# Output projection moved from fp32 matmuls to a three-pass float32r high/low split, with a reordered closing pipeline over ScalarE, VectorE, TensorE and the DMA queue

A Trainium2 kernel in raw Bass, reviewed for correctness before it was run.

## The reference

~~~python
import numpy as np
import jax
import jax.numpy as jnp
def _softmax(x, axis=-1):
    return jax.nn.softmax(x, axis=axis)
def _gelu(x):
    return jax.nn.gelu(x, approximate=True)
def _silu(x):
    return jax.nn.silu(x)
def _sigmoid(x):
    return jax.nn.sigmoid(x)
def _layernorm(x, axis=-1, eps=1e-5):
    m = jnp.mean(x, axis=axis, keepdims=True)
    v = jnp.var(x, axis=axis, keepdims=True)
    return (x - m) / jnp.sqrt(v + eps)
def _scatter_add(tgt, idx, src, axis=0):
    return tgt.at[idx].add(src)
def _segment_sum(src, seg, n):
    return jax.ops.segment_sum(src, seg, n)
kernel_name = 'mk_conv_preact_d1_conv_nhwc512_8095c8'
def setup_inputs(seed: int = 0):
    np.random.seed(seed)
    _w = jnp.asarray
    def _rec_inputs():
        import jax
        import jax.numpy as jnp
        _gk = jax.random.key(seed)
        x = -0.0005963 + 1.001 * jax.random.normal(jax.random.fold_in(_gk, 1), (2, 64, 48, 512), jnp.float32)
        return x
    x = _rec_inputs()
    def _L0_conv_setup():
        import jax, jax.numpy as jnp
        import numpy as np
        EMBED_DIM = 512
        N_HEADS = 8
        HEAD_DIM = EMBED_DIM // N_HEADS
        MAX_H = 64
        MAX_W = 48
        B, H, W = (2, 64, 48)
        def _rel_bias(rel_row_tab, rel_col_tab, height, width):
            row_idx = jnp.repeat(jnp.arange(height), width)
            col_idx = jnp.tile(jnp.arange(width), height)
            rel_row = jnp.clip(row_idx[:, None] - row_idx[None, :] + MAX_H - 1, 0, 2 * MAX_H - 2)
            rel_col = jnp.clip(col_idx[:, None] - col_idx[None, :] + MAX_W - 1, 0, 2 * MAX_W - 2)
            bias = rel_row_tab[rel_row] + rel_col_tab[rel_col]
            return jnp.transpose(bias, (2, 0, 1))
        key = jax.random.key(seed)
        k1, k2, k3, k4, k5 = jax.random.split(key, 5)
        x = jax.random.normal(k1, (B, H, W, EMBED_DIM), dtype=jnp.float32)
        w_qkv = jax.random.normal(k2, (EMBED_DIM, 3 * EMBED_DIM), dtype=jnp.float32) * EMBED_DIM ** (-0.5)
        w_out = jax.random.normal(k3, (EMBED_DIM, EMBED_DIM), dtype=jnp.float32) * EMBED_DIM ** (-0.5)
        rel_row_tab = jax.random.normal(k4, (2 * MAX_H - 1, N_HEADS), dtype=jnp.float32) * 0.02
        rel_col_tab = jax.random.normal(k5, (2 * MAX_W - 1, N_HEADS), dtype=jnp.float32) * 0.02
        return {'x': x, 'w_qkv': w_qkv, 'w_out': w_out, 'rel_row_tab': rel_row_tab, 'rel_col_tab': rel_col_tab}
    _L0_conv_all = _L0_conv_setup()
    _L0_conv_in = {k: v for k, v in _L0_conv_all.items() if k in ('w_qkv', 'w_out', 'rel_row_tab', 'rel_col_tab', )}
    del _L0_conv_all
    return {
        "x": x,
        "L0_conv_w_qkv": _L0_conv_in["w_qkv"],
        "L0_conv_w_out": _L0_conv_in["w_out"],
        "L0_conv_rel_row_tab": _L0_conv_in["rel_row_tab"],
        "L0_conv_rel_col_tab": _L0_conv_in["rel_col_tab"],
    }
def reference(x, L0_conv_w_qkv, L0_conv_w_out, L0_conv_rel_row_tab, L0_conv_rel_col_tab):
    import jax
    import jax.numpy as jnp
    def _L0_conv_ref(x, w_qkv, w_out, rel_row_tab, rel_col_tab):
        import jax, jax.numpy as jnp
        import numpy as np
        EMBED_DIM = 512
        N_HEADS = 8
        HEAD_DIM = EMBED_DIM // N_HEADS
        MAX_H = 64
        MAX_W = 48
        B, H, W = (2, 64, 48)
        def _rel_bias(rel_row_tab, rel_col_tab, height, width):
            row_idx = jnp.repeat(jnp.arange(height), width)
            col_idx = jnp.tile(jnp.arange(width), height)
            rel_row = jnp.clip(row_idx[:, None] - row_idx[None, :] + MAX_H - 1, 0, 2 * MAX_H - 2)
            rel_col = jnp.clip(col_idx[:, None] - col_idx[None, :] + MAX_W - 1, 0, 2 * MAX_W - 2)
            bias = rel_row_tab[rel_row] + rel_col_tab[rel_col]
            return jnp.transpose(bias, (2, 0, 1))
        b, h, w, d = x.shape
        s = h * w
        x_flat = x.reshape(b, s, d)
        qkv = x_flat @ w_qkv
        qkv = qkv.reshape(b, s, 3, N_HEADS, HEAD_DIM)
        qkv = jnp.transpose(qkv, (2, 0, 3, 1, 4))
        q, k, v = (qkv[0], qkv[1], qkv[2])
        scale = HEAD_DIM ** (-0.5)
        attn = jnp.einsum('bhqd,bhkd->bhqk', q, k) * scale
        attn = attn + _rel_bias(rel_row_tab, rel_col_tab, h, w)[None]
        attn = jax.nn.softmax(attn, axis=-1)
        out = jnp.einsum('bhqk,bhkd->bhqd', attn, v)
        out = jnp.transpose(out, (0, 2, 1, 3)).reshape(b, s, d)
        out = out @ w_out
        return out.reshape(b, h, w, d)
    def _gn(v, G=32, eps=1e-5):
        B_, H_, W_, C_ = v.shape
        g = v.reshape(B_, H_, W_, G, C_ // G)
        m = jnp.mean(g, axis=(1, 2, 4), keepdims=True)
        s = jnp.var(g, axis=(1, 2, 4), keepdims=True)
        return ((g - m) / jnp.sqrt(s + eps)).reshape(v.shape)
    def _ln_c(v, eps=1e-6):
        m = jnp.mean(v, axis=-1, keepdims=True)
        s = jnp.var(v, axis=-1, keepdims=True)
        return (v - m) / jnp.sqrt(s + eps)
    def _ln_t(v, eps=1e-5):
        m = jnp.mean(v, axis=-1, keepdims=True)
        s = jnp.var(v, axis=-1, keepdims=True)
        return (v - m) / jnp.sqrt(s + eps)
    def _to_tokens(v):
        B_, H_, W_, C_ = v.shape
        return v.reshape(B_, H_ * W_, C_)
    def _from_tokens(t, like):
        return t.reshape(like.shape)
    x = x + _L0_conv_ref(_gn(x), L0_conv_w_qkv, L0_conv_w_out, L0_conv_rel_row_tab, L0_conv_rel_col_tab)
    return x
_drawn_inputs = setup_inputs
def setup_inputs(seed=0):
    import zlib
    import numpy as np
    out = dict(_drawn_inputs(seed))
    spreads = {}
    factors = {'L0_conv_rel_row_tab': 64.0, 'L0_conv_rel_col_tab': 64.0}
    for name, (base, spread) in spreads.items():
        noise = np.random.default_rng([zlib.crc32(name.encode()), seed]).standard_normal(out[name].shape)
        drawn = base * np.exp(spread * noise) if base else spread * noise
        out[name] = jnp.asarray(drawn.astype(out[name].dtype))
    for name, factor in factors.items():
        out[name] = (out[name] * factor).astype(out[name].dtype)
    return out
~~~

## The kernel before

This version passed the check below.

Parts that the change does not touch are left out, as marked.

~~~python
from contextlib import ExitStack
import concourse.bass as bass
import numpy as np
from concourse import mybir
F32 = mybir.dt.float32
F32R = mybir.dt.float32r
BF16 = mybir.dt.bfloat16
ALU = mybir.AluOpType
ACT = mybir.ActivationFunctionType
AX_X = mybir.AxisListType.X
B, IMG_H, IMG_W, C = 2, 64, 48, 512
HEADS, D = 8, 64
S = IMG_H * IMG_W
NIT = B * HEADS
CB = 16
NCB = IMG_W // CB
TR = 128 // CB
NA = IMG_H // TR
KU = S // NCB
GT = 4
GQ = GT * 128
NG = S // GQ
NU = GT * NCB
NP = S // 256
UR = 2 * IMG_H - TR
QB = 16
NQB = GQ // (QB * CB)
WR = 2 * IMG_H - QB
ND = 2 * NCB - 1
MROWS = 1 + 2 * (QB + CB - 1)
KB = D + MROWS
CT = C // 128
TT = 512
NTT = S // TT
NORM_G = 16
EPS = 1e-5
SCALE = D ** -0.5
LOWEST = float(np.finfo(np.float32).min)
NM = 12
UNIT_STEP = [0, 1, 1, 3, 3, 4, 5, 6, 6, 8, 8, 9]
PT = 4
FILLS = [f for s in range(NP) for f in [("S", s)] + [("M", u) for u in range(NU) if UNIT_STEP[u] == s]]
NSLOT = 3
assert len(FILLS) % NSLOT == 0 and NU % NSLOT == 0
HALF_STEP, ADD_STEP, MERGE_STEP, SUM_STEP, INV_STEP, DIAG_STEP, BC_STEP, OUT_STEP = 1, 1, 2, 3, 4, 5, 6, 7
TABLE_STEPS = [3, 4, 5, 6, 7, 8]
BUILDS = {
# ... lines 48 to 54 left out
ROW_BUILDS = [(g, what[1], what[2]) for (g, s), what in BUILDS.items() if what[0] == "R"]
HI_STEP, LO_STEPS = 9, (10, 11)
FIRST_ROWS = (2, 3, 4, 1)
# ... lines 58 to 65 left out
def attention_kernel(nc, xT, w_qkv, w_out, row_win, col_win, row_rows, col_rows, col_less, neg_lo,
                     onehots, ident_in, avg_in, outT):
    with ExitStack() as ctx:
        def sb(name, shape, dt=F32, stack=ctx):
            return stack.enter_context(nc.sbuf_tensor(name, shape, dt))
        def sem(name):
            return ctx.enter_context(nc.semaphore(name))
        q_dram = nc.dram_tensor("q_scratch", [NIT, 2, D, S], F32).ap()
        k_dram = nc.dram_tensor("k_scratch", [NIT, 2, D, S], F32).ap()
        v_dram = nc.dram_tensor("v_scratch", [NIT, S, D], F32).ap()
        o_dram = nc.dram_tensor("o_scratch", [NIT, D, S], F32).ap()
# ... lines 77 to 103 left out
            acc_d = sb("acc_d", [128, 2, GQ], F32, two)
            acc_p = sb("acc_p", [128, 2, GQ], F32, two)
            acc = sb("acc", [128, GQ], F32, two)
            diag = sb("diag", [128, GT, 128], F32, two)
            ident_r = sb("ident_r", [128, 128], F32R, two)
            ones = sb("ones", [128, D], F32, two)
            row_t = sb("row_t", [128, UR], F32, two)
            col_t = sb("col_t", [128, NCB, NCB, CB], F32, two)
            rrow_t = sb("rrow_t", [128, WR], F32, two)
            rcol_t = sb("rcol_t", [128, ND, CB], F32, two)
            rless_t = sb("rless_t", [128, ND, CB], F32, two)
            neg_lo_t = sb("neg_lo_t", [128, 1], F32, two)
            o_sum = sb("o_sum", [D, GQ], F32, two)
            o_out = sb("o_out", [D, GQ], F32, two)
            maxes = sb("maxes", [128, 2, GT, NCB], F32, two)
            neg_max = sb("neg_max", [128, 2, GT], F32R, two)
            inv_t = sb("inv_t", [128, GT], F32, two)
        with ExitStack() as three:
            o_in = sb("o_in", [128, 2, CT, TT], F32, three)
            x_in = sb("x_in", [128, 2, CT, TT], F32, three)
            y_out = sb("y_out", [128, 2, CT, TT], F32, three)
            wo_sb = sb("wo_sb", [128, CT, C], F32, three)
        ps = ctx.enter_context(nc.psum_tensor("ps", [128, 8, 512], F32))
        ps_slot = [ps[:, 2 * i:2 * i + 2, :] for i in range(NSLOT)]
        ps_o = ps[:, 6, :]
        ps_x = ps[:, 7, :]
        x_loaded = [sem(f"x_loaded{i}") for i in range(B * CT)]
        consts_loaded = sem("consts_loaded")
        w_loaded = sem("w_loaded")
        w_hi_done = sem("w_hi_done")
        w_lo_done = sem("w_lo_done")
        stats_own = sem("stats_own")
        stats_step = sem("stats_step")
        group_avg = sem("group_avg")
        root_done = sem("root_done")
        x_normed = sem("x_normed")
        x_hi_done = sem("x_hi_done")
        x_lo_done = sem("x_lo_done")
        proj_done = sem("proj_done")
        hi_done = sem("hi_done")
        lo_done = sem("lo_done")
        v_done = sem("v_done")
        qk_stored = [sem(f"qk_stored{i}") for i in range(4)]
        v_stored = [sem(f"v_stored{i}") for i in range(4)]
# ... lines 148 to 166 left out
        max_ready = sem("max_ready")
        max_row = sem("max_row")
        max_row_set = sem("max_row_set")
        pair_filled = sem("pair_filled")
        exp_done = sem("exp_done")
        pair_used = sem("pair_used")
        dve_added = sem("dve_added")
        pool_added = sem("pool_added")
        acc_merged = sem("acc_merged")
        acc_ready = sem("acc_ready")
        sums_ready = sem("sums_ready")
        inv_ready = sem("inv_ready")
        diag_ready = sem("diag_ready")
        bc_ready = sem("bc_ready")
        o_ready = sem("o_ready")
        half_ready = sem("half_ready")
        o_summed = sem("o_summed")
        o_scaled = sem("o_scaled")
        o_stored = sem("o_stored")
        wo_loaded = sem("wo_loaded")
        in_loaded = [sem("in_loaded0"), sem("in_loaded1")]
        out_proj = sem("out_proj")
        out_added = sem("out_added")
        out_stored = [sem("out_stored0"), sem("out_stored1")]
        PROJ0, LO0, V0, QKST0, VST0, OADD0, OUT0 = 2 * NM, 8, 4, 32, 16, CT * B, 16
        def wait(eng, s, value):
            if not (isinstance(value, int) and value <= 0):
                eng.wait_ge(s, value)
        def over_heads(eng, head):
            head(0, True, False)
            with eng.Fori(1, NIT - 1) as it:
                head(it, False, False)
            head(NIT - 1, False, True)
        def after(it, g):
            return (it, g + 1) if g + 1 < NG else (it + 1, 0)
        def before(it, g):
            return (it, g - 1) if g > 0 else (it - 1, NG - 1)
        def pair_free(eng, it, g, s):
            it, g, s = (it, g, s - PT) if s >= PT else (*before(it, g), s - PT + NP)
            G = it * NG + g
            if isinstance(G, int) and G < 0:
                return
            eng.wait_ge(pair_used, NP * G + s + 1)
            if s % 2 == 0:
                eng.wait_ge(dve_added, (NP // 2 - 1) * G + max(s // 2, 1))
            else:
# ... lines 213 to 215 left out
        def _(sp):
# ... lines 217 to 227 left out
            with sp.Fori(0, NTT) as i:
                for b in range(B):
                    n = 2 * i + b
                    for m in range(8):
                        sp.wait_ge(lo_done, LO0 + 8 * n + m + 1)
                        dram = q_dram if m < 4 else k_dram
                        for hh in range(2):
# ... lines 235 to 239 left out
                    for s in range(4):
                        sp.wait_ge(v_done, V0 + 4 * n + s + 1)
                        sp.dma_start(
                            v_dram[b * HEADS:(b + 1) * HEADS, bass.ds(i * TT + s * 128, 128), :].rearrange(
# ... lines 244 to 246 left out
            for s in range(4):
                sp.wait_ge(qk_stored[s], QKST0 + 32 * 2 * B * NTT)
                sp.wait_ge(v_stored[s], VST0 + 16 * B * NTT)
            sp.wait_ge(proj_done, PROJ0 + NM * B * NTT)
            def load_k(tensor, done, it, c):
                sp.dma_start(tensor[:, c * KU:(c + 1) * KU].bitcast(F32),
                             k_dram[it, :, :, c * KU:(c + 1) * KU].rearrange("l d n -> (l d) n")
# ... lines 254 to 294 left out
            def head(it, first, last):
                for g in range(NG):
                    G = it * NG + g
# ... lines 298 to 329 left out
            sp.wait_ge(o_stored, 16 * NIT * NG)
            sp.dma_start(wo_sb[:], w_out.rearrange("(c p) n -> p c n", p=128)).then_inc(wo_loaded, 16)
            def load_tile(i, b):
                tok = bass.ds(i * TT, TT)
                for c in range(CT):
                    sp.dma_start(o_in[:, b, c, :], o_dram[b * HEADS + 2 * c:b * HEADS + 2 * c + 2, :, tok]
                                 .rearrange("h d n -> (h d) n")).then_inc(in_loaded[b], 16)
                sp.dma_start(x_in[:, b], xT[b, :, tok].rearrange("(c p) n -> p c n", p=128)).then_inc(
                    in_loaded[b], 16)
            load_tile(0, 0)
            load_tile(0, 1)
            def tile_out(i, last):
                for b in range(B):
                    sp.wait_ge(out_added, OADD0 + CT * (B * i + b + 1))
                    sp.dma_start(outT[b, :, bass.ds(i * TT, TT)].rearrange("(c p) n -> p c n", p=128),
                                 y_out[:, b]).then_inc(out_stored[b], 16)
                    if not last:
                        load_tile(i + 1, b)
# ... lines 348 to 350 left out
            for b in range(B):
                sp.wait_ge(out_stored[b], OUT0 + 16 * NTT)
        @block.tensor
        def _(pe):
            pe.wait_ge(consts_loaded, 32)
            for k in range(2):
                pe.wait_ge(stats_step, k + 1)
                nc.tensor.matmul(ps[:, 0, 0:B * CT], avg, stat[:, k, :], start=True, stop=True).then_inc(
                    group_avg, 1)
            pe.wait_ge(w_hi_done, CT)
            pe.wait_ge(w_lo_done, CT)
            pe.wait_ge(stats_step, 3)
            with pe.Fori(0, NTT) as i:
                for b in range(B):
                    n = 2 * i + b
                    pe.wait_ge(x_lo_done, n + 1)
                    for m in range(NM):
                        was = m - 8 if m >= 8 else m + 4
                        of = n if m >= 8 else n - 1
                        if was < 8:
                            pe.wait_ge(lo_done, LO0 + 8 * of + was + 1)
                        else:
                            pe.wait_ge(v_done, V0 + 4 * of + was - 8 + 1)
                        bank = ps[:, (b * NM + m) % 8, :]
                        steps = [(w, x, c) for c in range(CT)
                                 for w, x in ((w_hi, x_hi), (w_hi, x_lo), (w_lo, x_hi))]
                        for k, (w, x, c) in enumerate(steps):
# ... lines 378 to 381 left out
                            mm = nc.tensor.matmul(bank, lhs, rhs, start=(k == 0), stop=(k == len(steps) - 1))
                        mm.then_inc(proj_done, 1)
            pe.wait_ge(lo_done, LO0 + 8 * B * NTT)
            pe.wait_ge(v_done, V0 + 4 * B * NTT)
            pe.wait_ge(ones_set, 1)
            def drained(it, g, fill, has_units):
                back, (kind, n) = user_before(FILLS.index(fill), lambda f: f[0] == "S" or has_units)
                G = it * NG + g - back
# ... lines 390 to 393 left out
            def max_unit(it, g, u, slot):
# ... lines 395 to 399 left out
                for half in range(2):
                    mm = nc.tensor.matmul(
                        ps_slot[slot][:, half, :], q_hi[:, g % 3, t * 128:(t + 1) * 128],
                        k_mov[:, c * KU + half * 512:c * KU + (half + 1) * 512], start=True, stop=True)
                mm.then_inc(unit_filled, 1)
            def max_rows(it, g):
                pe.wait_ge(max_ready, GT * (it * NG + g + 1))
                for t in range(GT):
                    mm = nc.tensor.matmul(
                        ps_x[:, t * 128:(t + 1) * 128],
                        neg_max[:, g % 2, t:t + 1].to_broadcast([128, 128]), ident_r[:],
                        start=True, stop=True)
                mm.then_inc(max_row, 1)
            def score_pair(it, g, s, slot):
                G = it * NG + g
# ... lines 415 to 421 left out
                for h in range(2):
# ... lines 423 to 430 left out
                    mm = nc.tensor.matmul(bank, k_st[:, j * 128:(j + 1) * 128], q_hi[:, g % 3, :],
                                          start=False, stop=True, skip_group_check=True)
                mm.then_inc(pair_filled, 1)
            def products(it, g, s):
                G = it * NG + g
# ... lines 436 to 440 left out
                for h in range(2):
                    mm = nc.tensor.matmul(ps_o[h * D:(h + 1) * D, :], v_sb[:, 2 * s + h, :],
                                          pT[:, s % PT, h, :], start=(s == 0), stop=(s == NP - 1))
                mm.then_inc(pair_used, 1)
            def row_sums(it, g):
                pe.wait_ge(acc_ready, it * NG + g + 1)
                for t in range(GT):
                    mm = nc.tensor.matmul(ps_x[:, t:t + 1], acc[:, t * 128:(t + 1) * 128], ones[:, 0:1],
                                          start=True, stop=True)
                mm.then_inc(sums_ready, 1)
            def broadcast(it, g):
                pe.wait_ge(diag_ready, it * NG + g + 1)
# ... lines 453 to 471 left out
                            if kind == "S" and n == s:
                                drained(it, g, (kind, n), has_units)
                                score_pair(it, g, n, FILLS.index((kind, n)) % NSLOT)
                            elif kind == "M" and UNIT_STEP[n] == s and has_units:
                                drained(it, g, (kind, n), has_units)
                                max_unit(*after(it, g), n, FILLS.index((kind, n)) % NSLOT)
                        if s == 2:
                            products(it, g, 0)
                        if s > 1:
                            products(it, g, s - 1)
                        if s == 0 and not (first and g == 0):
                            products(*before(it, g), NP - 1)
                        if not (first and g == 0):
                            if s == SUM_STEP:
                                row_sums(*before(it, g))
                            if s == BC_STEP:
                                broadcast(*before(it, g))
            over_heads(pe, head)
            products(NIT - 1, NG - 1, NP - 1)
            row_sums(NIT - 1, NG - 1)
            broadcast(NIT - 1, NG - 1)
            pe.wait_ge(wo_loaded, 16)
            pe.wait_ge(o_scaled, NIT * NG)
            with pe.Fori(0, NTT) as i:
                for b in range(B):
                    pe.wait_ge(in_loaded[b], 16 * (CT + 1) * (i + 1))
                    pe.wait_ge(out_added, OADD0 + CT * (B * (i - 1) + b + 1))
                    for m in range(CT):
                        for c in range(CT):
                            mm = nc.tensor.matmul(ps[:, b * CT + m, :], wo_sb[:, c, m * 128:(m + 1) * 128],
                                                  o_in[:, b, c, :], start=(c == 0), stop=(c == CT - 1))
                        mm.then_inc(out_proj, 1)
        @block.scalar
        def _(act):
            for c in range(CT):
                act.wait_ge(w_loaded, 16 * (c + 1))
                nc.scalar.activation(w_hi[:, c, :], w_raw, ACT.Copy).then_inc(w_hi_done, 1)
            act.wait_ge(stats_step, 3)
            nc.scalar.activation(stat[:, 3, :], stat[:, 2, :], ACT.Sqrt).then_inc(root_done, 1)
            def split_x(i, b):
                act.wait_ge(x_normed, 2 * i + b + 1)
                nc.scalar.activation(x_hi[:, b], x_sb[:, b * CT:(b + 1) * CT, bass.ds(i * TT, TT)],
                                     ACT.Copy).then_inc(x_hi_done, 1)
            def evacuate(i, b):
                n = 2 * i + b
                for m in range(NM):
                    act.wait_ge(proj_done, PROJ0 + NM * n + m + 1)
                    bank = ps[:, (b * NM + m) % 8, :]
                    if m < 8:
                        act.wait_ge(qk_stored[m % 4], QKST0 + 32 * (2 * n + m // 4))
                        nc.scalar.activation(qk_stage[:, m % 4, 0, :], bank, ACT.Copy,
                                             scale=SCALE if m < 4 else 1.0).then_inc(hi_done, 1)
                    else:
                        act.wait_ge(v_stored[m - 8], VST0 + 16 * n)
                        nc.scalar.activation(v_stage[:, m - 8, :], bank, ACT.Copy).then_inc(v_done, 1)
            split_x(0, 0)
            with act.Fori(0, NTT - 1) as i:
                split_x(i, 1)
                evacuate(i, 0)
# ... lines 531 to 534 left out
            evacuate(NTT - 1, 1)
            act.wait_ge(proj_done, PROJ0 + NM * B * NTT)
            for s in range(4):
                act.wait_ge(qk_stored[s], QKST0 + 32 * 2 * B * NTT)
                act.wait_ge(v_stored[s], VST0 + 16 * B * NTT)
            act.wait_ge(onehots_loaded, 48)
            nc.scalar.activation(q_rows[D:128], pT[D:128, 0], ACT.Copy).then_inc(onehots_set, 1)
            act.wait_ge(consts_loaded, 32)
            nc.scalar.activation(ident_r[:], ident[:], ACT.Copy).then_inc(onehots_set, 1)
            def copy_rows(it, g, k):
                qb, c = k // NCB, k % NCB
                first_row = IMG_H - QB - QB * (NQB * (g % 2) + qb)
                nc.scalar.activation(
                    k_rows[D:128, g % 2, qb, c * KU:(c + 1) * KU],
                    rows[D:128, c - g // 2 + NCB - 1, first_row * CB:first_row * CB + KU].bitcast(F32),
                    ACT.Copy).then_inc(k_rows_set, 1)
            def set_max_row(it, g):
                act.wait_ge(max_row, it * NG + g + 1)
                nc.scalar.activation(q_rows[D:D + 1, g % 2, :], ps_x[0:1, :], ACT.Copy).then_inc(max_row_set, 1)
            def exp(it, g, s):
                G = it * NG + g
                pair_free(act, it, g, s)
                act.wait_ge(pair_filled, NP * G + s + 1)
                slot = FILLS.index(("S", s)) % NSLOT
                nc.scalar.activation(pT[:, s % PT], ps_slot[slot], ACT.Exp).then_inc(exp_done, 1)
            def half(it, g):
                act.wait_ge(pair_used, NP * (it * NG + g + 1))
                wait(act, o_scaled, it * NG + g)
                nc.scalar.activation(o_sum[:], ps_o[D:2 * D, :], ACT.Copy).then_inc(half_ready, 1)
            def round_rows(n, d):
                act.wait_ge(rows_summed, n + 1)
                nc.scalar.activation(rows[D:128, d, :], rows_sum[D:128], ACT.Copy).then_inc(rows_rounded, 1)
            for n, d in enumerate(FIRST_ROWS):
                round_rows(n, d)
            act.wait_ge(rows_ready, 2 * len(FIRST_ROWS))
            for k in range(NQB * NCB):
                copy_rows(0, 0, k)
            set_max_row(0, 0)
            def head(it, first, last):
                for g in range(NG):
                    for s in range(NP):
                        if s == HALF_STEP and not (first and g == 0):
                            half(*before(it, g))
                        if s == NP - 1 and not (last and g == NG - 1):
                            set_max_row(*after(it, g))
                        exp(it, g, s)
                        if s in TABLE_STEPS and not (last and g == NG - 1):
                            nit, ng = after(it, g)
                            if s == TABLE_STEPS[0] and ng % 2 == 0:
                                built = len(FIRST_ROWS) + ND * it + {0: 4, 2: 0, 4: 1}[ng]
                                act.wait_ge(rows_ready, 2 * built)
                            copy_rows(nit, ng, TABLE_STEPS.index(s))
                        for k, (bg, d, nxt) in enumerate(ROW_BUILDS):
                            if (bg, HI_STEP) == (g, s) and not (nxt and last):
                                act.wait_ge(k_rows_set, NQB * NCB * (it * NG + g + 2))
                                round_rows(len(FIRST_ROWS) + ND * it + k, d)
            over_heads(act, head)
            half(NIT - 1, NG - 1)
        @block.gpsimd
        def _(pool):
            pool.wait_ge(proj_done, PROJ0 + NM * B * NTT)
            for s in range(4):
                pool.wait_ge(qk_stored[s], QKST0 + 32 * 2 * B * NTT)
                pool.wait_ge(v_stored[s], VST0 + 16 * B * NTT)
            nc.gpsimd.memset(ones[:], 1.0).then_inc(ones_set, 1)
            group_reg = pool.alloc_register("groups")
            pool.reg_mov(group_reg, 0)
            def build_bias(it, cb, kb):
                pool.wait_ge(bias_in, 32 * (it + 1))
                nc.gpsimd.tensor_tensor(
                    bias[:, cb, kb, :].rearrange("p (u j) -> p u j", j=CB),
                    row_t[:].unsqueeze(2).to_broadcast([128, UR, CB]),
                    col_t[:, cb, kb, :].unsqueeze(1).to_broadcast([128, UR, CB]), ALU.add
                ).then_inc(bias_ready, 1)
            def sum_rows(n, d):
                wait(pool, rows_ready, 2 * n)
                nc.gpsimd.tensor_tensor(
                    rows_sum[:].rearrange("p (u j) -> p u j", j=CB),
                    rrow_t[:].unsqueeze(2).to_broadcast([128, WR, CB]),
                    rcol_t[:, d, :].unsqueeze(1).to_broadcast([128, WR, CB]), ALU.add
                ).then_inc(rows_summed, 1)
            def subtract_columns(it):
                pool.wait_ge(rows_in, 48 * (it + 1))
                nc.gpsimd.tensor_tensor(rcol_t[:], rcol_t[:], rless_t[:], ALU.subtract
                                        ).then_inc(cols_less, 1)
                pool.wait_ge(cols_less, it + 1)
            def add_pair(it, g, s):
                G = it * NG + g
# ... lines 623 to 628 left out
                else:
                    pool.wait_ge(pool_added, n - 1)
                    src = acc_p[:]
                nc.gpsimd.tensor_tensor(acc_p[:], src, pT[:, s % PT], ALU.add).then_inc(pool_added, 1)
            def diagonals(it, g):
                pool.reg_add(group_reg, group_reg, 1)
# ... lines 635 to 645 left out
            def head(it, first, last):
                for g in range(NG):
                    G = it * NG + g
                    for s in range(NP):
# ... lines 650 to 652 left out
                            add_pair(it, g, s - 1)
                        if s == DIAG_STEP and not (first and g == 0):
                            diagonals(*before(it, g))
                        what = BUILDS.get((g, s))
                        if what is None or (what[-1] and last):
                            continue
                        if what[0] == "E":
                            wait(pool, unit_maxed, NU * (G + 1))
                            build_bias(it + what[-1], what[1], what[2])
                        else:
                            k = ROW_BUILDS.index((g, *what[1:]))
                            if k == 1:
                                subtract_columns(it + 1)
                            sum_rows(len(FIRST_ROWS) + ND * it + k, what[1])
            over_heads(pool, head)
            add_pair(NIT - 1, NG - 1, NP - 1)
            diagonals(NIT - 1, NG - 1)
        @block.vector
        def _(dve):
            unit_reg = dve.alloc_register("units")
            dve.reg_mov(unit_reg, 0)
            for s, value in ((proj_done, PROJ0), (lo_done, LO0), (v_done, V0), (out_added, OADD0),
                             *((q, QKST0) for q in qk_stored), *((q, VST0) for q in v_stored),
                             *((q, OUT0) for q in out_stored)):
                dve.sem_inc(s, value)
            own_n = 0
            def own(op):
                nonlocal own_n
                own_n += 1
                op.then_inc(stats_own, 1)
                dve.wait_ge(stats_own, own_n)
            for i in range(B * CT):
                if i < CT:
                    dve.wait_ge(w_hi_done, i + 1)
                    nc.vector.tensor_tensor(w_lo[:, i, :], w_raw, w_hi[:, i, :].bitcast(F32), ALU.subtract
                                            ).then_inc(w_lo_done, 1)
                dve.wait_ge(x_loaded[i], 16)
                for k in range(NTT):
                    op = nc.vector.bn_stats(bn[:, k, :], x_sb[:, i, k * TT:(k + 1) * TT])
                own(op)
                own(nc.vector.bn_aggr(mv[:, i, :], bn))
            V = nc.vector
            V.tensor_copy(stat[:, 0, :], mv[:, :, 0]).then_inc(stats_step, 1)
            dve.wait_ge(group_avg, 1)
            own(V.tensor_copy(stat[:, 4, :], ps[:, 0, 0:B * CT]))
            own(V.tensor_tensor(stat[:, 5, :], stat[:, 0, :], stat[:, 4, :], ALU.subtract))
            own(V.tensor_tensor(stat[:, 6, :], stat[:, 5, :], stat[:, 5, :], ALU.mult))
            V.tensor_tensor(stat[:, 1, :], stat[:, 6, :], mv[:, :, 1], ALU.add).then_inc(stats_step, 1)
            dve.wait_ge(group_avg, 2)
            V.tensor_scalar(stat[:, 2, :], ps[:, 0, 0:B * CT], EPS, None, ALU.add).then_inc(stats_step, 1)
            dve.wait_ge(root_done, 1)
            own(V.reciprocal(stat[:, 5, :], stat[:, 3, :]))
            own(V.tensor_tensor(stat[:, 6, :], stat[:, 2, :], stat[:, 5, :], ALU.mult))
            own(V.tensor_tensor(stat[:, 7, :], stat[:, 6, :], stat[:, 3, :], ALU.add))
            own(V.tensor_scalar(stat[:, 5, :], stat[:, 7, :], 0.5, None, ALU.mult))
            own(V.reciprocal(stat[:, 8, :], stat[:, 5, :]))
            def normalised(i, b):
                dve.wait_ge(proj_done, PROJ0 + NM * (2 * i + b - 1))
                for c in range(CT):
                    k = b * CT + c
# ... lines 713 to 716 left out
            def low_x(i, b):
                dve.wait_ge(x_hi_done, 2 * i + b + 1)
                nc.vector.tensor_tensor(x_lo[:, b], x_sb[:, b * CT:(b + 1) * CT, bass.ds(i * TT, TT)],
                                        x_hi[:, b].bitcast(F32), ALU.subtract).then_inc(x_lo_done, 1)
            def low_qk(i, b):
                n = 2 * i + b
                for m in range(8):
                    dve.wait_ge(hi_done, 8 * n + m + 1)
                    stage = qk_stage[:, m % 4]
                    nc.vector.scalar_tensor_tensor(
                        out=stage[:, 1, :], in0=ps[:, (b * NM + m) % 8, :], scalar=SCALE if m < 4 else 1.0,
                        in1=stage[:, 0, :].bitcast(F32), op0=ALU.mult, op1=ALU.subtract).then_inc(lo_done, 1)
            normalised(0, 0)
            low_x(0, 0)
# ... lines 731 to 740 left out
            low_qk(NTT - 1, 1)
            dve.wait_ge(proj_done, PROJ0 + NM * B * NTT)
            for s in range(4):
                dve.wait_ge(qk_stored[s], QKST0 + 32 * 2 * B * NTT)
                dve.wait_ge(v_stored[s], VST0 + 16 * B * NTT)
            dve.wait_ge(onehots_loaded, 48)
            def low_rows(n, d, part):
# ... lines 748 to 750 left out
                nc.vector.scalar_tensor_tensor(
                    out=r, in0=r.bitcast(F32), scalar=neg_lo_t[D:128], in1=rows_sum[D:128, at],
                    op0=ALU.mult, op1=ALU.add).then_inc(rows_ready, 1)
            def max_unit(it, g, u):
                G, t, c = it * NG + g, u // NCB, u % NCB
                U = NU * G + u
# ... lines 757 to 765 left out
                nc.vector.tensor_tensor_reduce(
                    out=junk[:, c, :], in0=ps_slot[slot].rearrange("p a n -> p (a n)"),
                    in1=bias[:, cb, c, row:row + KU], scale=1.0, scalar=LOWEST,
                    op0=ALU.add, op1=ALU.max, accum_out=maxes[:, g % 2, t, c:c + 1]).then_inc(unit_maxed, 1)
                if c == NCB - 1:
                    dve.wait_ge(unit_maxed, U + 1)
                    nc.vector.tensor_reduce(neg_max[:, g % 2, t:t + 1], maxes[:, g % 2, t, :], AX_X, ALU.max,
                                            negate=True).then_inc(max_ready, 1)
            def add_pair(it, g, s):
                G = it * NG + g
# ... lines 776 to 780 left out
                else:
                    dve.wait_ge(dve_added, n - 1)
                    src = acc_d[:]
                nc.vector.tensor_tensor(acc_d[:], src, pT[:, s % PT], ALU.add).then_inc(dve_added, 1)
            def merge(it, g):
                G = it * NG + g
                dve.wait_ge(pool_added, (NP // 2 - 1) * (G + 1))
                dve.wait_ge(dve_added, (NP // 2 - 1) * (G + 1))
                nc.vector.tensor_tensor(acc_d[:], acc_d[:], acc_p[:], ALU.add).then_inc(acc_merged, 1)
                dve.wait_ge(acc_merged, G + 1)
                nc.vector.tensor_tensor(acc[:], acc_d[:, 0, :], acc_d[:, 1, :], ALU.add).then_inc(acc_ready, 1)
            def inverse(it, g):
                dve.wait_ge(sums_ready, it * NG + g + 1)
                nc.vector.reciprocal(inv_t[:], ps_x[:, 0:GT]).then_inc(inv_ready, 1)
            def add_half(it, g):
                G = it * NG + g
                dve.wait_ge(half_ready, G + 1)
                nc.vector.tensor_tensor(o_sum[:], ps_o[0:D, :], o_sum[:], ALU.add).then_inc(o_summed, 1)
            def output(it, g):
                G = it * NG + g
                dve.wait_ge(bc_ready, G + 1)
                wait(dve, o_stored, 16 * G)
                dve.wait_ge(o_summed, G + 1)
                nc.vector.tensor_tensor(o_out[:], ps_x[0:D, :], o_sum[:], ALU.mult).then_inc(o_scaled, 1)
            for n, d in enumerate(FIRST_ROWS):
                low_rows(n, d, 0)
                low_rows(n, d, 1)
            for u in range(NU):
                max_unit(0, 0, u)
            def head(it, first, last):
                for g in range(NG):
                    for s in range(NP):
                        if not (first and g == 0):
                            if s == ADD_STEP:
                                add_half(*before(it, g))
                            if s == MERGE_STEP:
                                merge(*before(it, g))
                            if s == INV_STEP:
                                inverse(*before(it, g))
                            if s == OUT_STEP:
                                output(*before(it, g))
                        if s >= 3 and s % 2 == 1:
                            add_pair(it, g, s - 1)
                        if not (last and g == NG - 1):
                            for u in range(NU):
                                if UNIT_STEP[u] == s:
                                    max_unit(*after(it, g), u)
                        for k, (bg, d, nxt) in enumerate(ROW_BUILDS):
                            if bg == g and s in LO_STEPS and not (nxt and last):
                                low_rows(len(FIRST_ROWS) + ND * it + k, d, LO_STEPS.index(s))
            over_heads(dve, head)
            add_half(NIT - 1, NG - 1)
            merge(NIT - 1, NG - 1)
            inverse(NIT - 1, NG - 1)
            output(NIT - 1, NG - 1)
            with dve.Fori(0, NTT) as i:
                for b in range(B):
                    dve.wait_ge(out_stored[b], OUT0 + 16 * i)
                    dve.wait_ge(in_loaded[b], 16 * (CT + 1) * (i + 1))
                    for m in range(CT):
                        dve.wait_ge(out_proj, CT * (B * i + b) + m + 1)
                        nc.vector.tensor_tensor(y_out[:, b, m, :], ps[:, b * CT + m, :], x_in[:, b, m, :],
                                                ALU.add).then_inc(out_added, 1)
def kernel(x, L0_conv_w_qkv, L0_conv_w_out, L0_conv_rel_row_tab, L0_conv_rel_col_tab):
    from concourse import bacc
    from concourse.bass_utils import run_bass_kernel_spmd
    row_tab, col_tab = np.asarray(L0_conv_rel_row_tab), np.asarray(L0_conv_rel_col_tab)
    xT = np.asarray(x).reshape(B, IMG_H, NCB, CB, C).transpose(0, 4, 2, 1, 3).reshape(B, C, S)
    p = np.arange(128)
    row_at = (p // CB)[:, None] - np.arange(UR)[None, :] + (IMG_H - TR) + IMG_H - 1
    blocks = np.arange(NCB) * CB
    col = np.arange(CB)
    col_at = ((p % CB)[:, None, None, None] + blocks[None, :, None, None] - blocks[None, None, :, None]
              - col[None, None, None, :] + IMG_W - 1)
    r_at = np.arange(QB)[:, None] - np.arange(WR)[None, :] + (IMG_H - QB) + IMG_H - 1
    c_at = (col[:, None, None] - (np.arange(ND) - (NCB - 1))[None, :, None] * CB - col[None, None, :]
            + IMG_W - 1)
    R, Cc = row_tab.T[:, r_at], col_tab.T[:, c_at]
    row_rows = np.zeros((HEADS, 128, WR), row_tab.dtype)
    col_rows = np.zeros((HEADS, 128, ND, CB), col_tab.dtype)
    col_less = np.zeros((HEADS, 128, ND, CB), col_tab.dtype)
    neg_lo = np.zeros((64, 1), np.float32)
    hots = np.zeros((64, GQ), np.float32)
    col_rows[:, D] = 1
# ... lines 865 to 878 left out
    arrays = {
        "xT": xT, "w_qkv": np.asarray(L0_conv_w_qkv), "w_out": np.asarray(L0_conv_w_out),
        "row_win": np.tile(row_tab.T[:, row_at], (B, 1, 1)),
        "col_win": np.tile(col_tab.T[:, col_at], (B, 1, 1, 1, 1)),
        "row_rows": np.tile(row_rows, (B, 1, 1)), "col_rows": np.tile(col_rows, (B, 1, 1, 1)),
        "col_less": np.tile(col_less, (B, 1, 1, 1)), "neg_lo": neg_lo, "onehots": hots,
# ... lines 885 to 889 left out
    aps = [nc.dram_tensor(k, v.shape, mybir.dt.from_np(v.dtype), kind="ExternalInput").ap()
           for k, v in arrays.items()]
    out = nc.dram_tensor("outT", (B, C, S), F32, kind="ExternalOutput").ap()
# ... lines 893 to 897 left out
~~~

## The change

The closing projection by `w_out` stops using plain F32 operands. It uses the scheme the QKV projection already has: ScalarE rounds a high part to float32r, VectorE subtracts to get the low part, and TensorE accumulates hi·hi, hi·lo and lo·hi in one PSUM group. VectorE's loop is skewed so that the low part of the next tile is ready before the residual add of the current one. `out_proj` gains a starting offset so that ScalarE's buffer-reuse waits hold from the first trip.

~~~diff
--- before.py
+++ after.py
@@ -121,9 +121,13 @@
         with ExitStack() as three:
             o_in = sb("o_in", [128, 2, CT, TT], F32, three)
             x_in = sb("x_in", [128, 2, CT, TT], F32, three)
             y_out = sb("y_out", [128, 2, CT, TT], F32, three)
+            o_hi = sb("o_hi", [128, 2, CT, TT], F32R, three)
+            o_lo = sb("o_lo", [128, 2, CT, TT], F32R, three)
             wo_sb = sb("wo_sb", [128, CT, C], F32, three)
+            wo_hi = sb("wo_hi", [128, CT, C], F32R, three)
+            wo_lo = sb("wo_lo", [128, CT, C], F32R, three)
         ps = ctx.enter_context(nc.psum_tensor("ps", [128, 8, 512], F32))
         ps_slot = [ps[:, 2 * i:2 * i + 2, :] for i in range(NSLOT)]
         ps_o = ps[:, 6, :]
         ps_x = ps[:, 7, :]
@@ -184,12 +188,16 @@
         o_scaled = sem("o_scaled")
         o_stored = sem("o_stored")
         wo_loaded = sem("wo_loaded")
         in_loaded = [sem("in_loaded0"), sem("in_loaded1")]
+        wo_hi_done = sem("wo_hi_done")
+        wo_lo_done = sem("wo_lo_done")
+        o_hi_done = sem("o_hi_done")
+        o_lo_done = sem("o_lo_done")
         out_proj = sem("out_proj")
         out_added = sem("out_added")
         out_stored = [sem("out_stored0"), sem("out_stored1")]
-        PROJ0, LO0, V0, QKST0, VST0, OADD0, OUT0 = 2 * NM, 8, 4, 32, 16, CT * B, 16
+        PROJ0, LO0, V0, QKST0, VST0, OPROJ0, OADD0, OUT0 = 2 * NM, 8, 4, 32, 16, CT * B, CT * B, 16
         def wait(eng, s, value):
             if not (isinstance(value, int) and value <= 0):
                 eng.wait_ge(s, value)
         def over_heads(eng, head):
@@ -489,18 +497,20 @@
             over_heads(pe, head)
             products(NIT - 1, NG - 1, NP - 1)
             row_sums(NIT - 1, NG - 1)
             broadcast(NIT - 1, NG - 1)
-            pe.wait_ge(wo_loaded, 16)
+            pe.wait_ge(wo_lo_done, 1)
             pe.wait_ge(o_scaled, NIT * NG)
             with pe.Fori(0, NTT) as i:
                 for b in range(B):
-                    pe.wait_ge(in_loaded[b], 16 * (CT + 1) * (i + 1))
+                    pe.wait_ge(o_lo_done, B * i + b + 1)
                     pe.wait_ge(out_added, OADD0 + CT * (B * (i - 1) + b + 1))
                     for m in range(CT):
-                        for c in range(CT):
-                            mm = nc.tensor.matmul(ps[:, b * CT + m, :], wo_sb[:, c, m * 128:(m + 1) * 128],
-                                                  o_in[:, b, c, :], start=(c == 0), stop=(c == CT - 1))
+                        steps = [(w, o, c) for c in range(CT)
+                                 for w, o in ((wo_hi, o_hi), (wo_hi, o_lo), (wo_lo, o_hi))]
+                        for k, (w, o, c) in enumerate(steps):
+                            mm = nc.tensor.matmul(ps[:, b * CT + m, :], w[:, c, m * 128:(m + 1) * 128],
+                                                  o[:, b, c, :], start=(k == 0), stop=(k == len(steps) - 1))
                         mm.then_inc(out_proj, 1)
         @block.scalar
         def _(act):
             for c in range(CT):
@@ -589,8 +599,15 @@
                                 act.wait_ge(k_rows_set, NQB * NCB * (it * NG + g + 2))
                                 round_rows(len(FIRST_ROWS) + ND * it + k, d)
             over_heads(act, head)
             half(NIT - 1, NG - 1)
+            act.wait_ge(wo_loaded, 16)
+            nc.scalar.activation(wo_hi[:], wo_sb[:], ACT.Copy).then_inc(wo_hi_done, 1)
+            with act.Fori(0, NTT) as i:
+                for b in range(B):
+                    act.wait_ge(in_loaded[b], 16 * (CT + 1) * (i + 1))
+                    act.wait_ge(out_proj, OPROJ0 + CT * (B * (i - 1) + b + 1))
+                    nc.scalar.activation(o_hi[:, b], o_in[:, b], ACT.Copy).then_inc(o_hi_done, 1)
         @block.gpsimd
         def _(pool):
             pool.wait_ge(proj_done, PROJ0 + NM * B * NTT)
             for s in range(4):
@@ -670,9 +687,9 @@
         @block.vector
         def _(dve):
             unit_reg = dve.alloc_register("units")
             dve.reg_mov(unit_reg, 0)
-            for s, value in ((proj_done, PROJ0), (lo_done, LO0), (v_done, V0), (out_added, OADD0),
+            for s, value in ((proj_done, PROJ0), (lo_done, LO0), (v_done, V0), (out_proj, OPROJ0), (out_added, OADD0),
                              *((q, QKST0) for q in qk_stored), *((q, VST0) for q in v_stored),
                              *((q, OUT0) for q in out_stored)):
                 dve.sem_inc(s, value)
             own_n = 0
@@ -832,16 +849,31 @@
             add_half(NIT - 1, NG - 1)
             merge(NIT - 1, NG - 1)
             inverse(NIT - 1, NG - 1)
             output(NIT - 1, NG - 1)
-            with dve.Fori(0, NTT) as i:
-                for b in range(B):
-                    dve.wait_ge(out_stored[b], OUT0 + 16 * i)
-                    dve.wait_ge(in_loaded[b], 16 * (CT + 1) * (i + 1))
-                    for m in range(CT):
-                        dve.wait_ge(out_proj, CT * (B * i + b) + m + 1)
-                        nc.vector.tensor_tensor(y_out[:, b, m, :], ps[:, b * CT + m, :], x_in[:, b, m, :],
-                                                ALU.add).then_inc(out_added, 1)
+            dve.wait_ge(wo_hi_done, 1)
+            nc.vector.tensor_tensor(wo_lo[:], wo_sb[:], wo_hi[:].bitcast(F32), ALU.subtract
+                                    ).then_inc(wo_lo_done, 1)
+            def low_o(i, b):
+                dve.wait_ge(o_hi_done, B * i + b + 1)
+                nc.vector.tensor_tensor(o_lo[:, b], o_in[:, b], o_hi[:, b].bitcast(F32), ALU.subtract
+                                        ).then_inc(o_lo_done, 1)
+            def add_x(i, b):
+                dve.wait_ge(out_stored[b], OUT0 + 16 * i)
+                dve.wait_ge(in_loaded[b], 16 * (CT + 1) * (i + 1))
+                for m in range(CT):
+                    dve.wait_ge(out_proj, OPROJ0 + CT * (B * i + b) + m + 1)
+                    nc.vector.tensor_tensor(y_out[:, b, m, :], ps[:, b * CT + m, :], x_in[:, b, m, :],
+                                            ALU.add).then_inc(out_added, 1)
+            low_o(0, 0)
+            with dve.Fori(0, NTT - 1) as i:
+                low_o(i, 1)
+                add_x(i, 0)
+                low_o(i + 1, 0)
+                add_x(i, 1)
+            low_o(NTT - 1, 1)
+            add_x(NTT - 1, 0)
+            add_x(NTT - 1, 1)
 def kernel(x, L0_conv_w_qkv, L0_conv_w_out, L0_conv_rel_row_tab, L0_conv_rel_col_tab):
     from concourse import bacc
     from concourse.bass_utils import run_bass_kernel_spmd
     row_tab, col_tab = np.asarray(L0_conv_rel_row_tab), np.asarray(L0_conv_rel_col_tab)
~~~

## The check

The check is the build for the chip, then a run in the instruction-level simulator with its race detector on. The run must end, and the outputs must be finite and agree with the reference within bounds. The ways it can end:

A. it passes
B. a data race: two accesses to the same memory (SBUF, PSUM or DRAM) that nothing orders, a PSUM bank conflict among them
C. a semaphore race: a wait that different increments can meet, or an increment or clear that is not ordered with a wait and can change what the wait sees
D. deadlock or hang: instructions wait on each other for ever, whether the build finds the cycle, the simulator stops, or the run times out
E. NaN or inf turns up in an output or on the way
F. wrong values: finite, but they differ from the reference by more than the check allows
G. a read of memory that was never written or still holds another tile's data, or an access out of bounds
H. the build refuses the kernel: no space, an operand or instruction that the hardware rules do not allow, or a check of the builder such as low-precision accumulation
I. the chip stops the program with an error

## The review, before the run

**Phase boundary (checked first).** The stage-three tensors reuse the bytes of earlier stages, and they grow from 56 to 104 KiB per partition (five of 16 KiB, three of 8 KiB). That is well inside the roughly 208 KiB usable.

The new writers are ScalarE (`wo_hi`, `o_hi`) and VectorE (`wo_lo`, `o_lo`). ScalarE starts with `act.wait_ge(wo_loaded, 16)`. That DMA is issued after `sp.wait_ge(o_stored, 16 * NIT * NG)`, which follows the last `output`, hence the last broadcast, diagonals, merge, half and products. Builds for a next head are skipped when `last`, so nothing from phase two is left in flight. VectorE follows through `wo_hi_done`.

**`o_in`.** SP writes it, and ScalarE and VectorE's `low_o` read it. ScalarE waits `in_loaded[b]` at 80·(i+1), matching five DMAs of 16 each. `low_o` inherits that order through `o_hi_done`. The reload for trip i+1 waits for `out_added` of (i,b), which needs `out_proj`, `o_lo_done` and `o_hi_done` of (i,b). Both reads are therefore finished.

**`o_hi`.** Its readers are `low_o` and the matmuls. ScalarE waits `OPROJ0 + CT * (B * (i - 1) + b + 1)`: 4 and 8 on trip 0, both met by the initial 8, then 12 and 16 on trip 1. The value 12 is the fourth matmul group of (0,0). The matmuls waited for `o_lo_done`, so the VectorE read is covered as well.

**`o_lo`.** `low_o(i,b)` waits for `o_hi_done`, which ScalarE gives only after TensorE has finished (i-1,b).

**Weights.** TensorE waits `wo_lo_done`, which implies `wo_hi_done`. `wo_sb` is never overwritten.

**PSUM.** Banks are `b * CT + m`. TensorE reuses b's four banks only after `out_added` for (i-1,b). VectorE reads a bank only after that bank's last matmul has raised `out_proj`. The twelve matmuls carry one start and one stop in a single bank, with 512 fp32 columns. Trip 0 follows `o_scaled` and the closed phase chain.

**Counts.**
- `out_proj` starts at 8 and gains 8 per trip, reaching 56 after six trips. `add_x` waits `8 + 4*(2i+b) + m + 1`, so the last is 56.
- `o_hi_done` and `o_lo_done` reach 12, and the last wait is 12.
- Adds run (0,0), (0,1), (1,0) and so on, the order in which SP and TensorE count `out_added`.
- With NTT = 6 the skewed loop runs five trips, and its tail covers `low_o(5,1)`, `add_x(5,0)` and `add_x(5,1)`. Each tile is visited once.

**Deadlock.** The doubtful step is `low_o(i + 1, 0)` standing before `add_x(i, 1)`. It needs the load of (i+1,0), which SP issues after `add_x(i,0)`, already behind it. It also needs ScalarE past (i,1), whose load follows `add_x(i-1,1)`, also behind it. SP issues that load before it waits for (i,1). TensorE's (i,1) needs `low_o(i,1)`, which comes earlier. No cycle is left.

**Semaphore ownership.** `out_proj` is raised by VectorE's opening `sem_inc` and later by TensorE. TensorE's increments lie behind many VectorE waits, so the order is fixed. `proj_done` has the same pattern in the passing version.

**Types and numerics.** All four matmul operand tensors are F32R and written by rounding instructions, as `w_hi`, `x_hi` and their low parts are. The subtraction reads the high part through `.bitcast(F32)`. Only the lo·lo product is dropped. Every element is written before it is read. Both VectorE inputs start at partition 0, which satisfies the rule in the Trainium skill, "VectorE: DVE Perf Modes", about the start quadrants of two SBUF inputs.

**Least trusted place.** The wider aliasing with phase two, because its tail is partly elided. The `o_stored` chain covers all the users that can be seen.

Chances: A 92%, B 3%, C 1%, D 1%, E 0.5%, F 1%, G 0.5%, H 1%, I 0%.

Forecast: A.

## The result

The version passed the check.

## Which parts matter

Each of these was run through the same check:

- the change without its part at lines 497 to 502 (from `pe.wait_ge(in_loaded[b], 16 * (CT + 1) * (i + 1))`) of the kernel before: passed the check
- the change without its part at lines 593 to 593 (from `@block.gpsimd`) of the kernel before: deadlocked ("DeadlockException: Deadlock detected! / simulate(): machine quiescent with 7 timeline(s) still parked — deadlock: /   core 0 I-4667: parked on SemWait { wait: SyncWait { sync_type: semaphore, id: 183, ant_name: Some("wo_lo_done"), wait_mode: sem_ge_imm, wait_value: Some(1), wait_reg: None }, receive_overhead_ns: 12 }")
- the change without its part at lines 674 to 843 (from `for s, value in ((proj_done, PROJ0), (lo_done, LO0), (v_done, V0), (ou`) of the kernel before: deadlocked ("DeadlockException: Deadlock detected! / simulate(): machine quiescent with 7 timeline(s) still parked — deadlock: /   core 0 I-4667: parked on SemWait { wait: SyncWait { sync_type: semaphore, id: 183, ant_name: Some("wo_lo_done"), wait_mode: sem_ge_imm, wait_value: Some(1), wait_reg: None }, receive_overhead_ns: 12 }")

## Why

**Closing pipeline, no cycle.** The order that carries the risk is in VectorE's loop: `low_o(i, 1)`, `add_x(i, 0)`, `low_o(i + 1, 0)`, `add_x(i, 1)`.

- `low_o(i + 1, 0)` waits for `o_hi_done`. ScalarE gives that after `in_loaded[0]` reaches 80·(i+2).
- SP issues that load after `out_added` for (i,0), which `add_x(i, 0)` raised just ahead in VectorE's own order. SP serves b=0 before b=1.
- Had `low_o(i + 1, 1)` stood before `add_x(i, 1)`, its load would have waited for an add placed after it, and the program would stop (not run).

**The offset on `out_proj`.** On trip 0 ScalarE waits `OPROJ0 + CT * (B * (i - 1) + b + 1)`, which is 4 for b=0 and 8 for b=1. The opening `sem_inc` of 8 meets both.

- Without that increment ScalarE would wait at 4 for TensorE. TensorE waits for `o_lo_done`, which follows from ScalarE's own `o_hi_done` (not run alone).
- `add_x` moved by the same 8. Had it kept `CT * (B * i + b) + m + 1`, it could have read banks before their matmuls finished (not run).

**Buffer reuse.** `o_hi` and `o_lo` for (i,b) are written again only after `out_proj` for (i-1,b).

- A second chain gives the same order. `in_loaded[b]` for trip i rests on `out_added` for (i-1,b), and VectorE raises that after both `low_o(i-1,b)` and the wait on the matmuls.
- The run that put back the old waits and F32 matmuls in TensorE's loop passed. There the matmuls no longer wait for `o_lo_done`, so that wait is not needed to protect VectorE's read of `o_hi` in that run; by the code the load chain covers it.
- In the full version the `o_lo_done` wait is still what keeps TensorE from reading `o_lo` too early. A weaker wait there was not run.

**PSUM.** TensorE takes banks `b * CT + m` again after `out_added` for (i-1,b). VectorE reads a bank only after its `out_proj`. While b=0's banks are read, b=1's can be written in the other four.

**Producers that must exist.** Two runs deadlocked, both with a wait on `wo_lo_done` parked. The only such wait printed is TensorE's `pe.wait_ge(wo_lo_done, 1)`, ahead of its closing loop.

- Without ScalarE's closing part, nothing raises `wo_hi_done`. VectorE's `dve.wait_ge(wo_hi_done, 1)` stands before the subtraction that raises `wo_lo_done`, so VectorE stops there and TensorE waits for it.
- Without VectorE's parts, nothing raises `wo_lo_done` at all. The old closing adds then wait for an `out_proj` that TensorE, still before its loop, never raises. By the code ScalarE would also stop on trip 0 at `out_proj` 4, since the start of 8 went with the same part.

**Numbers.** Each of the four chunks adds three products, so twelve matmuls share one start and one stop. Of the four products only lo·lo is dropped. The split and the plain F32 product both pass.

**Not settled.** The runs do not separate the offset from the rest of VectorE's part. They give no error margin for the split. No single reuse wait was removed alone, so which of the two chains suffices is argued from code. The absence of a race over bytes shared with phase two rests on the passing check and the `o_stored` chain; parts of that phase are left out.

## On a chip

The pass leaves open how float32r rounding and its matmul compare with the simulator's on silicon; nothing shown settles that. A bank clash would be a hardware error by the Trainium skill's "PSUM — Partial Sum Buffer", and the printed code orders the closing banks through `o_scaled` and through increments attached to the matmuls and the adds.

## The review in hindsight

The forecast was right. The deciding step was the deadlock paragraph: `low_o(i + 1, 0)` "needs the load of (i+1,0), which SP issues after `add_x(i,0)`, already behind it". Together with the first-trip values 4 and 8 against the initial 8, it closed two places where this pipeline could have stopped.

Two points could have been fuller. For `o_hi` the review wrote "The matmuls waited for `o_lo_done`, so the VectorE read is covered as well". That holds for the full version. The run with the old TensorE loop passed without that wait, because there is a second cover: `in_loaded`, which rests on `out_added` for the previous trip, and the review did not use it there.

For `out_proj` it said TensorE's increments "lie behind many VectorE waits". What fixes that order here is that TensorE waits on a signal VectorE raises after its `sem_inc`. `pe.wait_ge(stats_step, k + 1)` is such a wait and would have been the line to quote.

The numerics were closed without an error figure, and the runs give none either.

## What to carry to other kernels

When a new stage is put between a load and its consumer on other engines, list each new semaphore with every producer and place each producer in its engine's code order. Two runs here stopped on `wo_lo_done` because a link of that chain was gone. In a skewed loop, check that no early step needs a load released by a step placed after it on the same engine. Before saying which wait protects a buffer, look for a second path: the run with the old matmul loop shows that a wait can be absent while another chain still orders VectorE's read. That is no ground to drop the wait, since TensorE's reads of `o_hi` and `o_lo` were gone in that run.
